# A change to a kernel

A Trainium2 kernel in raw Bass. Each change is traced through the code before it is run; then its result is given, and at the end why.

## The inputs

From the reference program:

~~~python
kernel_name = 'mk_macaron_d2_jaxref_r4_19f759'
~~~

The reference program's inputs, by name, type and shape:

~~~text
L0_attn_hidden_states: float32 [2, 2048, 256]
L0_attn_Wq: float32 [256, 256]
L0_attn_bq: float32 [256]
L0_attn_Wk: float32 [256, 256]
L0_attn_bk: float32 [256]
L0_attn_Wv: float32 [256, 256]
L0_attn_bv: float32 [256]
L0_attn_W1: float32 [256, 256]
L0_attn_b1: float32 [256]
L0_attn_W2: float32 [256, 16]
L0_attn_b2: float32 [16]
L0_ffn_wg: float32 [256, 8]
L0_ffn_W: float32 [8, 256, 256]
L0_ffn_b: float32 [8, 256]
L1_attn_W_in: float32 [256, 256]
L1_attn_b_in: float32 [256]
L1_attn_W_out: float32 [256, 256]
L1_attn_b_out: float32 [256]
L1_attn_decay: float32 []
L1_attn_mix: float32 []
L1_ffn_Wg: float32 [256, 8]
L1_ffn_bg: float32 [8]
L1_ffn_W1: float32 [8, 256, 256]
L1_ffn_b1: float32 [8, 256]
L1_ffn_W2: float32 [8, 256, 256]
L1_ffn_b2: float32 [8, 256]
~~~

## The kernel

This version passes the check below. Parts that the changes do not touch are left out, as marked.

~~~python
from contextlib import ExitStack
import numpy as np
import concourse.bass as bass
from concourse import mybir
ALU = mybir.AluOpType
ACT = mybir.ActivationFunctionType
AX_X = mybir.AxisListType.X
F32 = mybir.dt.float32
BF16 = mybir.dt.bfloat16
I32 = mybir.dt.int32
F32R = mybir.dt.float32r
P = 128
B, S = 2, 2048
D = 256
KD = D // P
T = B * S
NT = T // P
TB = S // P
E = 8
CAP = T // E
NJ0 = T // P
NJ1 = 40
RW = D + 3
REGION = T + P
SPARE = E * REGION
GROUP = 8
TOKEN_CUTS = ((0, 4), (4, 8), (8, 16), (16, 24), (24, 32))
H = 16
DH = D // H
BANK = 512
LN_EPS = 1e-5
STD_EPS = 1e-6
NORM_MIN = 1e-4
PHASES = ("moe0", "attn", "moe0", "moe1", "mixer", "moe1")
VC = 2 * DH + 2
VP = 3 * VC
RING = 6
LAG = 2
STAGE_FLOATS = 31232
KEPT = (4 * KD + 1) * E * D
ROUNDED = 3 * 2 * D
COLUMNS = 4
RING_X = 5
AHEAD = 5
ACT_KT = (1, 4, 6, 9, 11, 14)
class Queue:
    def __init__(self, eng, sem):
        self.eng, self.sem, self.n, self.seen = eng, sem, 0, {}
    def wait(self, *ticks):
        for tick in ticks:
            if tick is None:
                continue
            if isinstance(tick, list):
                self.wait(*tick)
                continue
            sem, value = tick
            if self.seen.get(sem.name, 0) < value:
                self.eng.wait_ge(sem, value)
                self.seen[sem.name] = value
    def done(self, instruction):
        instruction.then_inc(self.sem, 1)
        self.n += 1
        return (self.sem, self.n)
    def last(self):
        return (self.sem, self.n) if self.n else None
class Transfers:
    def __init__(self, queue, sems):
        self.queue, self.sems, self.count, self.i = queue, sems, [0] * len(sems), 0
    def start(self, issue):
        k = self.i % len(self.sems)
        self.i += 1
        self.queue.wait((self.sems[k], self.count[k]) if self.count[k] else None)
        issue().then_inc(self.sems[k], 16)
        self.count[k] += 16
        return (self.sems[k], self.count[k])
    def all(self):
        return [(s, c) for s, c in zip(self.sems, self.count) if c]
def program(nc, a, out):
    with ExitStack() as ctx:
        build(nc, ctx, a, out)
def build(nc, ctx, a, out):
    def sb(name, shape, dt=F32):
        return ctx.enter_context(nc.sbuf_tensor(name, shape, dt))
    def sem(name):
        return ctx.enter_context(nc.semaphore(name))
    pe = Queue(nc.tensor, sem("pe_done"))
    dve = Queue(nc.vector, sem("dve_done"))
    act = Queue(nc.scalar, sem("act_done"))
# ... lines 89 to 93 left out
    gathers = Transfers(pool, [sem(f"gather{i}") for i in range(8)])
    def load(dst, src, *after):
        sp.wait(*after)
        return loads.start(lambda: nc.sync.dma_start(dst, src))
    def store(dst, src, *after):
        sp.wait(*after)
        return stores.start(lambda: nc.sync.dma_start(dst, src))
    dram = lambda name, rows, width: nc.dram_tensor(name, [rows, width], F32, kind="Internal").ap()
    empty0 = dram("moe0_empty_slots", T, RW)
# ... lines 103 to 105 left out
    bias_parts = nc.dram_tensor("bias_parts", [2, 3, E * D], BF16, kind="Internal").ap()
    zq_rows = nc.dram_tensor("q_rows", [B * H, S], F32, kind="Internal").ap()
    X = sb("residual", [P, NT, D])
    XN = sb("normed", [P, NT, RW])
    XTR = sb("normed_T", [P, 3, 2, KD, P])
    STATS = sb("ln_stats", [P, 8, 6])
    MV = sb("ln_mean_var", [P, NT, 2])
    SD = sb("ln_std", [P, NT])
    RSTD = sb("ln_rstd", [P, NT])
    SHIFTS = sb("ln_shift", [P, NT])
    LG, SC, TMP = (sb(n, [P, E, GROUP]) for n in ("logits", "score", "route_tmp"))
    CHOSEN = sb("chosen_bf", [P, E, GROUP + 1], BF16)
    POS = sb("position", [P, 2, E, GROUP + 1])
    sm = {n: sb("r_" + n, [P, NT]) for n in ("max", "rank", "den", "gate", "keep", "slot")}
    SLOT = sb("slot_of_token", [P, NT], I32)
    CE = sb("tile_counts", [P, 4, E])
    LE = sb("tile_cmp", [P, 3, NJ1, E])
    GAPS = LE[:, :, :, :].rearrange("p i j e -> p (i j e)")[:, 0:NT * E].rearrange("p (t e) -> p t e", t=NT)
    TJ = sb("tile_f", [P, 4, NJ1])
    EXI = sb("tile_columns", [P, NJ1], I32)
    ROWI = sb("tile_row", [P, NJ1], I32)
    PADI = sb("pad_rows", [P, E], I32)
    PAD = sb("pad_source", [P, RW - 1 + E])
    IDENT = sb("identity", [P, P])
    UTRI = sb("upper_bf", [P, P], BF16)
    ONESB = sb("ones_bf", [P, P], BF16)
    ONESF = sb("ones_f", [P, P])
    HALF = sb("half_col", [P, 1])
    EPS = sb("eps", [P, 2])
    REV = sb("rank_of_expert", [P, E])
    REGCOL = sb("expert_region", [P, E])
    JROW = sb("tile_spare_row", [P, 2, NJ1])
    M128 = sb("tile_start", [P, NT])
    JCOL = sb("tile_index", [P, NJ1])
    SCH = sb("key_scale", [P, TB, H])
# ... lines 141 to 143 left out
    BIAS = sb("top1_biases", [P, 2, E * D // P])
    BIAS3 = sb("top1_bias_parts", [P, 2, 3, E * D // P], BF16)
    psum = [ctx.enter_context(nc.psum_tensor(f"bank{i}", [P, BANK], F32)) for i in range(8)]
    bank_free = [None] * 8
    turn = [0]
    def take_bank(choice=range(6)):
        choice = list(choice)
        b = choice[turn[0] % len(choice)]
        turn[0] += 1
        pe.wait(bank_free[b])
        return b
    stage_memory = ExitStack()
    stage_count = [0]
    def renew(floats):
        stage_memory.close()
        stage_count[0] += 1
        whole = stage_memory.enter_context(nc.sbuf_tensor(f"stage{stage_count[0]}", [P, floats], F32))
        used = [0]
        def part(n, parts=P):
            used[0] += n
            assert used[0] <= floats, (used[0], floats)
            return whole[0:parts, used[0] - n:used[0]]
        return part
    x_rows = a["x"].rearrange("(t p) d -> p t d", p=P)
    x_ready = [None] * NT
    for lo, hi in TOKEN_CUTS:
        tick = load(X[:, lo:hi, :], x_rows[:, lo:hi, :])
# ... lines 171 to 205 left out
    def make_empty(EMPTY):
        pool.wait(pool.done(nc.gpsimd.memset(EMPTY, 0.0)))
        emptied = pool.done(io(number(EMPTY), [[P, NT]], T, 1))
        st["empty0"] = [store(tiles(by_slot[e]), EMPTY[:, e * CAP // P:(e + 1) * CAP // P, :], emptied) for e in range(E)]
    empty_made, spares_made = [], []
    def fill_scratch(EMPTY, *after):
        st["y_free"] = [store(tiles(y_rows[0:T, :]), EMPTY[:, :, 0:D], *after)]
        for n in range(2):
            pool.wait(biases_in[n])
            for i in range(3):
                pool.wait(pool.done(nc.gpsimd.tensor_copy(BIAS3[:, n, i, :], BIAS[:, n, :])))
                if i < 2:
                    pool.wait(pool.done(nc.gpsimd.tensor_tensor(BIAS[:, n, :], BIAS[:, n, :], BIAS3[:, n, i, :], ALU.subtract)))
            bias_split.append(store(bias_parts[n].rearrange("i (p c) -> p i c", p=P), BIAS3[:, n, :, :], pool.last()))
    def fill_spares(EMPTY, part, parts):
        cut = slice(part * NT // parts, (part + 1) * NT // parts)
        empty_made.append(store(tiles(empty0)[:, cut, :], EMPTY[:, cut, :]))
        if part:
            return
        spares = EMPTY[:, E:E + NJ1 - NT, :]
        spares_made.append(store(tiles(slots1[SPARE:SPARE + (NJ1 - NT) * P, :]), spares))
    st = {
        "xn_free": [],
        "empty0": None,
        "slots_free": [],
        "y_free": [],
        "arena_free": [],
        "xtr_free": [None] * 3,
    }
    def everything():
        return [q.last() for q in (pe, dve, act, pool)] + loads.all() + stores.all() + scatters.all() + gathers.all()
    def empty_slots():
        sp.wait(st["slots_free"], empty_made)
        st["empty0"] = stores.start(lambda: nc.sync.dma_start(by_slot, empty0.rearrange("(e r) d -> e r d", e=E)))
    x_pending = [None] * NT
    def current(t):
        if x_pending[t] is not None:
            update, x_pending[t] = x_pending[t], None
            update()
        return x_ready[t]
    def statistics(g):
        ticks = []
        for t in g:
            dve.wait(current(t), bn_free[t % 8])
            ticks.append(dve.done(nc.vector.bn_stats(STATS[:, t % 8, :], X[:, t, :])))
            if len(ticks) == 8 or t == g[-1]:
                for u, tick in zip(g[g.index(t) + 1 - len(ticks):], ticks):
                    dve.wait(tick)
                    bn_free[u % 8] = done = dve.done(nc.vector.bn_aggr(MV[:, u, :], STATS[:, u % 8, :]))
                ticks = []
        return done
    def scales(g, done):
        lo, hi = g[0], g[-1] + 1
        act.wait(done, consts)
        dve.wait(act.done(nc.scalar.activation(SD[:, lo:hi], MV[:, lo:hi, 1], ACT.Sqrt, bias=EPS[:, 0:1])))
        dve.wait(dve.done(nc.vector.reciprocal(RSTD[:, lo:hi], SD[:, lo:hi])))
        return dve.done(nc.vector.scalar_tensor_tensor(out=SHIFTS[:, lo:hi], in0=MV[:, lo:hi, 0], scalar=-1.0,
                                                       in1=RSTD[:, lo:hi], op0=ALU.mult, op1=ALU.mult))
    def normalise(t, dst, ready):
        act.wait(ready, x_ready[t])
        return act.done(nc.scalar.activation(dst, X[:, t, :], ACT.Identity, bias=SHIFTS[:, t:t + 1],
                                             scale=RSTD[:, t:t + 1]))
    def layernorm(tiles, dest):
        cuts = [0] + list(range(4, len(tiles), 8)) + [len(tiles)]
        groups = [tiles[lo:hi] for lo, hi in zip(cuts, cuts[1:])]
        ready = scales(groups[0], statistics(groups[0]))
        for i, g in enumerate(groups):
            following = groups[i + 1] if i + 1 < len(groups) else None
            done = statistics(following) if following else None
            for n, t in enumerate(g):
                if n == len(g) - 2 and following:
                    next_ready = scales(following, done)
                yield t, normalise(t, dest(t), ready)
            ready = next_ready if following else None
    bn_free = [None] * 8
    exps_free = [None]
    def route(kind, WG, part):
# ... lines 283 to 286 left out
        normed, evacuated, logits_made = [None] * NT, {}, {}
        slots = slots0 if kind == "moe0" else slots1
        dve.wait(consts)
        LT = part(3 * 2 * P, E).rearrange("e (r n) -> e r n", r=3)
        by_expert, lt_ready, lt_free = {}, {}, [None] * 3
        def logits(pair):
            slot = pair % 3
            b = by_expert[pair] = take_bank()
            pe.wait(evacuated[pair])
            for k in range(KD):
                ins = nc.tensor.matmul(psum[b][0:E, 0:2 * P], WG[:, k, :],
                                       XTR[:, slot, :, :, :].rearrange("p i k c -> p (i k c)")[:, k * 2 * P:(k + 1) * 2 * P],
                                       start=(k == 0), stop=(k == KD - 1))
            st["xtr_free"][slot] = lt_ready[pair] = pe.done(ins)
        def turn_logits(pair):
            slot, b = pair % 3, by_expert[pair]
            act.wait(lt_ready[pair], lt_free[slot], st["arena_free"])
            bank_free[b] = act.done(nc.scalar.activation(LT[:, slot, :], psum[b][0:E, 0:2 * P], ACT.Copy))
            group = 2 * pair // GROUP
            bank = 6 + group % 2
            pe.wait(bank_free[b], bank_free[bank])
            for i in range(2):
                t = (2 * pair + i) % GROUP
                ins = nc.tensor.transpose(psum[bank][:, t * E:(t + 1) * E], LT[:, slot, i * P:(i + 1) * P], IDENT[0:E, 0:E])
            lt_free[slot] = logits_made[group] = pe.done(ins)
        def step(ins):
            dve.wait(dve.done(ins))
        def place(group):
# ... lines 315 to 354 left out
            slots_ready = dve.last()
            pool.wait(slots_ready, numbered, st["slots_free"], st["empty0"] if kind == "moe0" else None)
            pool.wait(normed[hi - 1])
            nc.gpsimd.tensor_copy(XN[:, lo:hi, D + 1], MV[:, lo:hi, 0])
            pool.wait(pool.done(nc.gpsimd.tensor_copy(XN[:, lo:hi, D + 2], SD[:, lo:hi])))
            for t in range(lo, hi):
                pool.wait(normed[t])
# ... lines 362 to 364 left out
        def turn(pair):
            b = turned_bank[pair] = take_bank()
            pe.wait(normed[2 * pair + 1])
            for i in range(2):
                for k in range(KD):
                    ins = nc.tensor.transpose(psum[b][:, (2 * k + i) * P:(2 * k + i + 1) * P],
                                              XN[:, 2 * pair + i, k * P:(k + 1) * P], IDENT[:, :])
            turned[pair] = pe.done(ins)
        def take_turned(pair):
            b = turned_bank[pair]
            act.wait(turned[pair], st["xtr_free"][pair % 3])
            evacuated[pair] = bank_free[b] = act.done(nc.scalar.activation(
                XTR[:, pair % 3, :, :, :].rearrange("p i k c -> p (i k c)"), psum[b][:, :], ACT.Copy))
        def after_pair(pair):
            if 0 <= pair - LAG < NT // 2:
                take_turned(pair - LAG)
            if 0 <= pair - LAG - 1 < NT // 2:
                logits(pair - LAG - 1)
            if 0 <= pair - LAG - 2 < NT // 2:
                turn_logits(pair - LAG - 2)
                if 2 * (pair - LAG - 1) % GROUP == 0:
                    place(2 * (pair - LAG - 1) // GROUP - 1)
        pads_from = []
        turned, turned_bank = {}, {}
        for t, tick in layernorm(list(range(NT)), lambda t: XN[:, t, 0:D]):
# ... lines 390 to 437 left out
    def return_rows(YS_tile, number_of, *after, to=y_rows):
        pool.wait(*after, st["y_free"])
        return gathers.start(lambda: nc.gpsimd.indirect_dma_start(
            out=to, out_offset=bass.IndirectOffsetOnAxis(ap=number_of, axis=0), in_=YS_tile, in_offset=None))
    def add_rows(scale):
        back = gathers.all() + weights1
        last = []
        for lo, hi in TOKEN_CUTS:
# ... lines 446 to 448 left out
                def update(t=t, got=got):
                    dve.wait(got)
                    x_ready[t] = dve.done(nc.vector.scalar_tensor_tensor(
                        out=X[:, t, :], in0=XN[:, t, 0:D], scalar=scale(t), in1=X[:, t, :], op0=ALU.mult, op1=ALU.add))
                x_pending[t] = update
        st["y_free"] = last
        st["xn_free"] = []
    def add_all(tiles=range(NT)):
        for t in tiles:
            current(t)
    def moe0(before_moe1):
        first_time = not empty_made
        part = renew(STAGE_FLOATS if first_time else STAGE_FLOATS - KEPT)
        ring = 3
        WT = part(KD * E * D).rearrange("p (k e f) -> p k e f", k=KD, e=E)
        BB = part(E * D).rearrange("p (e f) -> p e f", e=E)
        XS = part(RING_X * 2 * RW).rearrange("p (r i d) -> p r i d", r=RING_X, i=2)
        XST = part(ring * 2 * D).rearrange("p (r i k c) -> p r i k c", r=ring, i=2, k=KD)
        YS = part(ring * 2 * D).rearrange("p (r i d) -> p r i d", r=ring, i=2)
        if first_time:
            EMPTY = part(NT * RW).rearrange("p (t d) -> p t d", d=RW)
            make_empty(EMPTY)
        weights = [load(WT[:, k, :, :], a["w0t"][:, k * P:(k + 1) * P, :].rearrange("e p f -> p e f"), st["arena_free"])
                   for k in range(KD)]
        weights.append(load(BB[:, :, :], a["b0"].partition_broadcast(P)))
        if st["empty0"] is None:
            empty_slots()
        scattered, gate_ready = route("moe0", WG0, part)
        if first_time:
            fill_scratch(EMPTY, act.last())
        st["empty0"] = None
        xs_free, xst_free, ys_free = [None] * RING_X, [None] * ring, [None] * ring
        n_pairs = NJ0 // 2
        xs_ready, xst_ready = {}, {}
        def fetch(j):
            xs_ready[j] = load(XS[:, j % RING_X, :, :], tiles(by_slot[2 * j * P // CAP, 2 * j * P % CAP:2 * j * P % CAP + 2 * P, :]), scattered,
                               xs_free[j % RING_X])
        def turn_pair(j):
            b = take_bank()
            pe.wait(xs_ready[j])
            for i in range(2):
                for k in range(KD):
                    ins = nc.tensor.transpose(psum[b][:, (2 * i + k) * P:(2 * i + k + 1) * P],
                                              XS[:, j % RING_X, i, k * P:(k + 1) * P], IDENT[:, :])
            pe.done(ins)
            act.wait(pe.last(), xst_free[j % ring], st["arena_free"])
            xst_ready[j] = bank_free[b] = act.done(nc.scalar.activation(
                XST[:, j % ring, :, :, :].rearrange("p i k c -> p (i k c)"), psum[b][:, :], ACT.Copy))
# ... lines 497 to 532 left out
    WEIGHT_PARTS = [(n, k) for n in range(2) for k in range(KD)]
    def keep_weights1():
        stage_memory.close()
        for name in ("hi", "lo"):
            for n in range(2):
                kept[name, n] = sb(f"w{n + 1}_{name}", [P, KD, E * D], F32R)
        for n in range(2):
            kept["bias", n] = sb(f"b{n + 1}_parts", [3, E * D], BF16)
        ctx.callback(stage_memory.close)
    weights1_raw = lambda n, k: XN[:, :, :].rearrange("p t d -> p (t d)")[:, (KD * n + k) * E * D:(KD * n + k + 1) * E * D]
    def load_weights1(n, k, scattered):
        weights1_in[n, k] = load(weights1_raw(n, k).rearrange("p (e f) -> p e f", e=E),
                                 a["w1" if n == 0 else "w2"][:, k * P:(k + 1) * P, :].rearrange("e p f -> p e f"),
                                 scattered)
        if k == 0:
            weights1.append(load(kept["bias", n][:, :], bias_parts[n], bias_split, st["arena_free"]))
    def split_weights1(n, k):
        raw, hi, lo = weights1_raw(n, k), kept["hi", n][:, k, :], kept["lo", n][:, k, :]
        act.wait(weights1_in[n, k], st["arena_free"])
        dve.wait(act.done(nc.scalar.activation(hi, raw, ACT.Copy)), st["arena_free"])
        weights1.append(dve.done(nc.vector.tensor_tensor(lo, raw, hi.bitcast(F32), ALU.subtract)))
    def moe1(to_out):
        part = renew(STAGE_FLOATS - KEPT - 4 * ROUNDED)
        ring = 3
        stage_sb = lambda name: stage_memory.enter_context(
            nc.sbuf_tensor(f"{name}{stage_count[0]}", [P, 2, ring, 2, KD, P], F32R))
        XS = part(RING_X * 2 * RW).rearrange("p (r i d) -> p r i d", r=RING_X, i=2)
        XST, HT = stage_sb("rows_T"), stage_sb("hidden_T")
        HS = part(ring * 2 * D).rearrange("p (r i d) -> p r i d", r=ring, i=2)
        YS = part(ring * 2 * D).rearrange("p (r i d) -> p r i d", r=ring, i=2)
        weights = weights1
        rings_free = st["arena_free"]
        scattered, tiles_ready = route("moe1", WG1, part)
        n_pairs = NJ1 // 2
        free = {n: [None] * RING_X for n in ("xs", "xst", "hs", "ht", "ys")}
# ... lines 568 to 571 left out
        def fetch(j):
            sp.wait(tiles_ready)
            ready["xs"][j] = []
            for i in range(2):
                row = nc.sync.value_load(ROWI[0:1, 2 * j + i:2 * j + i + 1], min_val=0, max_val=SPARE + (NJ1 - NT - 1) * P)
                ready["xs"][j].append(load(XS[:, j % RING_X, i, :], slots1[bass.ds(row, P), :], scattered, spares_made,
                                           free["xs"][j % RING_X], rings_free))
        def turn_pair(j, src, dst, SRC, DST):
# ... lines 580 to 587 left out
            if src != "xs":
                free[src][r] = turned
            act.wait(turned, free[dst][r])
            hi, lo = (DST[:, n, r, :, :, :].rearrange("p i k c -> p (i k c)") for n in range(2))
            rounded = act.done(nc.scalar.activation(hi, psum[b][:, :], ACT.Copy))
            dve.wait(rounded, free[dst][r])
            ready[dst][j] = bank_free[b] = dve.done(nc.vector.tensor_tensor(lo, psum[b][:, :], hi.bitcast(F32), ALU.subtract))
        def read_columns(t):
            pe.wait(tiles_ready)
            _, columns = nc.values_load_multi_w_load_instructions(
                EXI[0:1, t:t + COLUMNS], engines=(mybir.EngineType.PE,), min_val=0, max_val=(E - 1) * D,
                skip_runtime_bounds_check_because="route() takes the smaller of it and E - 1 before it multiplies by D")
            column.update(zip(range(t, t + COLUMNS), columns))
# ... lines 601 to 616 left out
        def first(j):
            b = layer(j, XST, 0, "xst")
            act.wait(pe.last(), free["hs"][j % ring])
            ready["hs"][j] = bank_free[b] = act.done(nc.scalar.activation(
                HS[:, j % ring, :, :].rearrange("p i d -> p (i d)"), psum[b][:, :], ACT.Gelu))
        def second(j):
            b = layer(j, HT, 1, "ht")
            ys = YS[:, j % ring, :, :]
            if to_out:
                dve.wait(ready["xs"][j], free["ys"][j % ring])
                for i in range(2):
                    xs = XS[:, j % RING_X, i, :]
# ... lines 629 to 633 left out
            else:
                dve.wait(pe.last(), free["ys"][j % ring])
                bank_free[b] = dve.done(nc.vector.tensor_copy(ys.rearrange("p i d -> p (i d)"), psum[b][:, :]))
            free["ys"][j % ring] = free["xs"][j % RING_X] = [
# ... lines 638 to 656 left out
    LNR = XTR[:, :, :, :, :].rearrange("p r i k c -> p r i (k c)")
    def turn_pair_of(pair, normed):
        slot = pair % 3
        act.wait(st["xtr_free"][slot])
        tick = [normed(i) for i in range(2)][-1]
        b = take_bank() if pair < TB // 2 else 6 + pair % 2
        pe.wait(tick, consts, bank_free[b])
        for i in range(2):
            for k in range(KD):
                ins = nc.tensor.transpose(psum[b][:, (2 * k + i) * P:(2 * k + i + 1) * P],
                                          LNR[:, slot, i, k * P:(k + 1) * P], IDENT[:, :])
        st["xtr_free"][slot] = pe.done(ins)
        return b, pe.last()
    def take_pair(pair, turned, XT):
        b, tick = turned
        at = 2 * (pair % (TB // 2)) * P
        act.wait(tick)
        bank_free[b] = act.done(nc.scalar.activation(
            XT[:, :, at:at + 2 * P], psum[b][:, :].rearrange("p (k c) -> p k c", k=KD), ACT.Copy))
        return bank_free[b]
    def transposed(XT, xt_free):
        act.wait(xt_free, st["xn_free"])
        normed = layernorm(list(range(TB)), lambda t: LNR[:, t // 2 % 3, t % 2, :])
        turned = {}
        for pair in range(TB // 2 + LAG):
            if pair < TB // 2:
                turned[pair] = turn_pair_of(pair, lambda i: next(normed)[1])
            if pair >= LAG:
                reached = range(((KD - 1) * S + 2 * (pair - LAG + 1) * P) // RW + 1)
                add_all(reached)
                act.wait([x_ready[t] for t in reached])
                tick = take_pair(pair - LAG, turned[pair - LAG], XT)
        add_all()
        act.wait([x_ready[t] for t in range(NT)])
        return tick
    def attention():
        xn = XN[:, :, :].rearrange("p t d -> p (t d)")
        XT = xn[:, 0:4096].rearrange("p (k n) -> p k n", k=KD)
        PT = xn[:, 4096:6144].rearrange("p (r m n) -> p r m n", r=2, m=KD)
        GT = xn[:, 6144:8192].rearrange("p (r m n) -> p r m n", r=2, m=KD)
        part = renew(STAGE_FLOATS)
        VOP_F = part(TB * H * VP // 2)
        VOP = VOP_F.bitcast(BF16).rearrange("p (t h c) -> p t h c", t=TB, h=H)
        signs_flat = part(RING * S // 2)
        SG = signs_flat.bitcast(BF16).rearrange("p (r n) -> p r n", r=RING)
        U = signs_flat[:, 0:2 * 4 * H * VC].rearrange("p (r t h c) -> p r t h c", r=2, t=4, h=H)
        QB = part(2 * S).rearrange("p (r n) -> p r n", r=2)
        Z = QB[0:H, :, :]
        HM = VOP_F[:, 0:2 * H * D].rearrange("p (s h l d) -> p s h l d", s=2, h=H, l=S // P)
        OS = part(S)
        QTM = part(TB * H).rearrange("p (t h) -> p t h", t=TB)
        KTM = part(TB * H).rearrange("p (t h) -> p t h", t=TB)
        NKT = part(TB * H).rearrange("p (t h) -> p t h", t=TB)
        A = part(2 * TB * VC).rearrange("p (r t c) -> p r t c", r=2, t=TB)
        BQK = A[:, 0, :, :].rearrange("p t c -> p (t c)")[:, 0:2 * D].rearrange("p (s d) -> p s d", s=2)
        N1 = part(2 * TB).rearrange("p (r t) -> p r t", r=2)
        N2 = part(2 * TB).rearrange("p (r t) -> p r t", r=2)
        CT = part(TB * DH).rearrange("p (t d) -> p t d", t=TB)
        WATT = {n: part(KD * D).rearrange("p (k n) -> p k n", k=KD) for n in ("wq", "wk", "wv", "wp1")}
        WP2 = part(KD * H).rearrange("p (k n) -> p k n", k=KD)
        BP1 = part(KD)
        BP2 = part(1, H)
        BVB = part(D)
        ROW = part(2 * D).rearrange("p (s d) -> p s d", s=2)
        MEANS = part(KD)
        MB = part(KD * P).rearrange("p (k c) -> p k c", k=KD)
        ZST = part(2 * 4 * 6, H).rearrange("p (s c x) -> p s c x", s=2, c=4)
        ZMV = part(2 * 2, H).rearrange("p (s x) -> p s x", s=2)
        ZS = part(3, H)
        TOT = part(H * 2 * DH, 1)
        CB = part(H, VP)
        free = st["arena_free"]
        wt = []
        for n in ("wq", "wk", "wv", "wp1"):
            wt.append(load(WATT[n], a[n].rearrange("(k p) n -> p k n", p=P), free))
        wt.append(load(WP2, a["wp2"].rearrange("(k p) n -> p k n", p=P), free))
        wt.append(load(BP1, a["bp1"], free))
        wt.append(load(BP2, a["bp2"], free))
        wt.append(load(BVB, a["bv"].partition_broadcast(P), free))
        pool.wait(free)
        cb_zero = pool.done(nc.gpsimd.memset(CB, 0.0))
        qb_ready, head_done = {}, {}
        pe_tile = {}
        sign_made = {}
        bank_of = lambda hh, c: (4 * hh + c) % 6
        evac = {}
        os_free, a_free, ct_free = [None], [[None], [None]], [None]
        prep_done = [None]
        next_turned = {}
        def turn_next(step, hh):
            pair = hh - (H - 1 - TB // 2) + TB // 2
            if hh >= H or not TB // 2 <= pair < TB:
                return
            if step == 0:
                act.wait(next_turned["xt_free"])
                next_turned["at"] = turn_pair_of(pair, lambda i: normalise(2 * pair + i, LNR[:, pair % 3, i, :], next_turned["ready"]))
            if step == 1:
                next_turned["tick"] = take_pair(pair, next_turned["at"], XT)
        def prepare(batch):
            bias_rows = [load(BQK[:, n, :], a[name].partition_broadcast(P), free, pool.last())
                         for n, name in enumerate(("bq", "bk"))]
            if batch == 0:
                xt = transposed(XT, pe.last())
            else:
                xt = next_turned["tick"]
            for q in (pe, dve, act):
                q.wait(wt, free)
            dve.wait(xt)
            dve.wait(dve.done(nc.vector.tensor_reduce(MEANS, XT[:, :, :], AX_X, ALU.add)))
            for k in range(KD):
                mb = dve.done(nc.vector.tensor_scalar(MB[:, k, :], ONESF[:, :], MEANS[:, k:k + 1], 1.0 / S,
                                                      ALU.mult, ALU.mult))
            z_ready = {}
            nchunk = S // BANK
            pt_free, gt_free = [None, None], [None, None]
            steps = [(s, c) for s in range(2) for c in range(nchunk)]
            pt_ready, gt_ready = {}, {}
            vop_read = pe.last()
            z_free = [sign_made.get(k) for k in list(sign_made)[-16:]]
            by_head = {}
            def project(s):
                W = WATT["wq"] if s == 0 else WATT["wk"]
                dve.wait(bias_rows, vop_read)
                for l in range(0, S // P, 2):
                    b = take_bank()
                    for i in range(2):
                        for k in range(KD):
                            tokens = XT[:, k, :].rearrange("p (n l) -> p l n", l=S // P)[:, l + i, :]
                            ins = nc.tensor.matmul(psum[b][:, i * D:(i + 1) * D], tokens, W[:, k, :],
                                                   start=(k == 0), stop=(k == KD - 1))
                    dve.wait(pe.done(ins))
                    bank_free[b] = by_head[s] = dve.done(nc.vector.tensor_tensor(
                        HM[:, s, :, l:l + 2, :].rearrange("p h l d -> p l h d"),
                        psum[b][:, :].rearrange("p (l h d) -> p l h d", l=2, h=H),
                        BQK[:, s, :].rearrange("p (h d) -> p h d", h=H).unsqueeze(1).broadcast_to([P, 2, H, DH]), ALU.add))
            def turn_rows(i):
                s, c = steps[i]
                pe.wait(by_head[s])
                for half in range(2):
                    b = take_bank()
                    for j in range(2):
                        row = HM[:, s, 4 * c + 2 * half + j, :, :].rearrange("p l d -> p (l d)")
                        for k in range(KD):
                            ins = nc.tensor.transpose(psum[b][:, (2 * k + j) * P:(2 * k + j + 1) * P],
                                                      row[:, k * P:(k + 1) * P], IDENT[:, :])
                    act.wait(pe.done(ins), pt_free[i % 2])
                    bank_free[b] = pt_ready[i] = act.done(nc.scalar.activation(
                        PT[:, i % 2, :, half * 2 * P:(half + 1) * 2 * P],
                        psum[b][:, :].rearrange("p (k c) -> p k c", k=KD), ACT.Copy))
            def hidden(i):
                pe.wait(pt_ready[i])
                for m in range(KD):
                    b = take_bank()
                    for k in range(KD):
                        ins = nc.tensor.matmul(psum[b][:, :], WATT["wp1"][:, k, m * P:(m + 1) * P], PT[:, i % 2, k, :],
                                               start=(k == 0), stop=(k == KD - 1))
                    act.wait(pe.done(ins), gt_free[i % 2])
                    bank_free[b] = gt_ready[i] = act.done(nc.scalar.activation(
                        GT[:, i % 2, m, :], psum[b][:, :], ACT.Gelu, bias=BP1[:, m:m + 1]))
                pt_free[i % 2] = pe.last()
            def score(i):
                s, c = steps[i]
                pe.wait(gt_ready[i])
                b = take_bank()
                for k in range(KD):
                    ins = nc.tensor.matmul(psum[b][0:H, :], WP2[:, k, :], GT[:, i % 2, k, :],
                                           start=(k == 0), stop=(k == KD - 1))
                gt_free[i % 2] = pe.done(ins)
                dve.wait(pe.last(), z_free)
                bank_free[b] = dve.done(nc.vector.tensor_scalar(Z[:, s, c * BANK:(c + 1) * BANK], psum[b][0:H, :],
                                                                BP2[:, 0:1], None, ALU.add))
                dve.wait(bank_free[b])
                z_ready[s] = dve.done(nc.vector.bn_stats(ZST[:, s, c, :], Z[:, s, c * BANK:(c + 1) * BANK]))
            u_free, v_made = [[None], [None]], {}
            def values(g):
# ... lines 832 to 838 left out
                            ins = nc.tensor.matmul(psum[b][:, i * D:(i + 1) * D], XT[:, k, t * P:(t + 1) * P], WATT["wv"][:, k, :],
                                                   start=(k == 0), stop=(k == KD - 1))
# ... lines 841 to 854 left out
            for k in range(KD):
                ins = nc.tensor.matmul(psum[b][:, 0:D], MB[:, k, :], WATT["wv"][:, k, :], start=(k == 0), stop=(k == KD - 1))
            dve.wait(pe.done(ins))
            bank_free[b] = dve.done(nc.vector.tensor_tensor(ROW[:, 1, :], psum[b][:, 0:D], BVB, ALU.add))
            dve.wait(bank_free[b])
            dve.wait(dve.done(nc.vector.tensor_tensor(ROW[:, 0, :], BVB, ROW[:, 1, :], ALU.subtract)))
            dve.wait(dve.done(nc.vector.tensor_scalar(ROW[:, 1, :], ROW[:, 0, :], 2.0, None, ALU.mult)))
            row_ready = dve.last()
            project(1)
            for i in range(len(steps) + 2):
                if i < len(steps):
                    turn_rows(i)
                if 0 <= i - 1 < len(steps):
                    hidden(i - 1)
                if 0 <= i - 2 < len(steps):
                    score(i - 2)
            rows_read = pe.last()
            dve.wait(z_ready[0], z_ready[1])
            for s in range(2):
                mv = dve.done(nc.vector.bn_aggr(ZMV[:, s, :], ZST[:, s, :, :].rearrange("p c x -> p (c x)")))
            dve.wait(mv)
# ... lines 876 to 948 left out
        def spread_q(hh, info):
            last = [sign_made[k] for k in sign_made if hh - 2 >= 0 and k // TB == hh - 2]
            act_dve = last + (info["z_read"] if hh % H < 2 else [])
            qb_ready[hh] = load(QB[:, hh % 2, :], zq_rows[hh, :].partition_broadcast(P), info["q_stored"], act_dve)
        def sign_tile(hh, kt, info):
            g = hh * TB + kt
            h = hh % H
            after = [qb_ready[hh], pe_tile.get(g - RING)]
            if kt in ACT_KT:
                act.wait(after, info["nkt"], info["parts"])
                sign_made[g] = act.done(nc.scalar.activation(SG[:, g % RING, :], QB[:, hh % 2, :], ACT.Sign,
                                                             bias=NKT[:, kt, h:h + 1]))
            else:
                dve.wait(after, info["nkt"], info["parts"])
                sign_made[g] = dve.done(nc.vector.tensor_scalar(SG[:, g % RING, :], QB[:, hh % 2, :], KTM[:, kt, h:h + 1],
                                                                0.5, ALU.is_gt, ALU.subtract))
        def accumulate(hh, kt, chunks, info):
            g = hh * TB + kt
            pe.wait(sign_made[g], info["parts"])
            for c in chunks:
                b = bank_of(hh, c)
                if kt == 0:
                    pe.wait(bank_free[b])
                ins = nc.tensor.matmul(psum[b][0:VP, :], VOP[:, kt, hh % H, :], SG[:, g % RING, c * BANK:(c + 1) * BANK],
                                       start=(kt == 0), stop=(kt == TB - 1))
            if chunks[-1] == 3:
                pe_tile[g] = pe.done(ins)
        def evacuate(hh, info):
            for c in range(4):
                b = bank_of(hh, c)
                act.wait(pe_tile[hh * TB + TB - 1], os_free[0], info["cb"])
                evac[hh, c] = bank_free[b] = act.done(nc.scalar.activation(
                    OS[0:VP, c * BANK:(c + 1) * BANK], psum[b][0:VP, :], ACT.Identity, bias=CB[:, hh % H:hh % H + 1]))
        turned, summed = {}, {}
        def turn_back(hh, c):
            b = 6 + c % 2
            pe.wait(evac[hh, c], bank_free[b])
            for i in range(4):
                ins = nc.tensor.transpose(psum[b][:, i * VP:(i + 1) * VP], OS[0:VP, (4 * c + i) * P:(4 * c + i + 1) * P],
                                          IDENT[0:VP, 0:VP])
            turned[hh, c] = pe.done(ins)
            if c == 3:
                os_free[0] = turned[hh, c]
        def sum_parts(hh, c):
            b = 6 + c % 2
            dve.wait(turned[hh, c], a_free[hh % 2])
            summed[hh, c] = bank_free[b] = dve.done(nc.vector.tensor_reduce(
                A[:, hh % 2, 4 * c:4 * c + 4, :],
                psum[b][:, 0:4 * VP].rearrange("p (i n c) -> p i c n", i=4, n=3), AX_X, ALU.add))
        norm = {}
        def norm_first(hh):
            r = hh % 2
            pool.wait(summed[hh, 3])
            q = QTM[:, :, hh % H]
            pool.wait(pool.done(nc.gpsimd.tensor_tensor(N1[:, r, :], A[:, r, :, 2 * DH], q, ALU.mult)))
            norm[hh] = pool.done(nc.gpsimd.tensor_tensor(N2[:, r, :], N1[:, r, :], A[:, r, :, 2 * DH + 1], ALU.subtract))
            pool.wait(pool.done(nc.gpsimd.tensor_tensor(CT, A[:, r, :, 0:DH], q.unsqueeze(2).broadcast_to([P, TB, DH]),
                                                        ALU.mult)))
            pool.wait(pool.done(nc.gpsimd.tensor_tensor(CT, CT, A[:, r, :, DH:2 * DH], ALU.subtract)))
        def norm_second(hh):
            r = hh % 2
            dve.wait(norm[hh])
            dve.wait(dve.done(nc.vector.tensor_scalar(N2[:, r, :], N2[:, r, :], NORM_MIN, None, ALU.max)))
            norm[hh] = dve.done(nc.vector.reciprocal(N1[:, r, :], N2[:, r, :]))
        def add_context(hh):
            r, batch, h = hh % 2, hh // H, hh % H
            pool.wait(norm[hh])
            pool.wait(pool.done(nc.gpsimd.tensor_tensor(CT, CT, N1[:, r, :].unsqueeze(2).broadcast_to([P, TB, DH]), ALU.mult)))
            x = X[:, batch * TB:(batch + 1) * TB, h * DH:(h + 1) * DH]
            a_free[r] = [pool.done(nc.gpsimd.tensor_tensor(x, x, CT, ALU.add))]
            pool.wait(a_free[r])
        def after_head(hh, kt):
            if kt in (6, 8, 10, 12):
                turn_back(hh, (kt - 6) // 2)
            if kt in (7, 9, 11, 13):
                sum_parts(hh, (kt - 7) // 2)
            if kt == 13:
                norm_first(hh)
            if kt == 15:
                norm_second(hh)
                add_context(hh)
# ... lines 1030 to 1059 left out
    def mixer():
        part = renew(STAGE_FLOATS - KEPT)
# ... lines 1062 to 1065 left out
        XT = ring(BANK + 1)
        OLD, INP, HT, STATE = ring(BANK), ring(BANK), ring(BANK), ring(BANK)
        WIN = part(KD * D).rearrange("p (k n) -> p k n", k=KD)
        WOUT = part(KD * D).rearrange("p (k n) -> p k n", k=KD)
        BIN = part(KD)
        BOUT = part(D)
        SCAL = part(3)
        TMPO = part(2 * 2 * D).rearrange("p (r i d) -> p r i d", r=2, i=2)
        free = st["arena_free"]
        wt = [load(WIN, a["win_t"].rearrange("(k p) n -> p k n", p=P), free),
# ... lines 1076 to 1079 left out
              load(SCAL[:, 1:2], a["mix"].partition_broadcast(P), free)]
        pool.wait(wt)
        scal = pool.done(nc.gpsimd.tensor_scalar(SCAL[:, 2:3], SCAL[:, 1:2], -1.0, 1.0, ALU.mult, ALU.add))
        xt_free, old_free, inp_free, ht_free, state_free = ([None] * r2 for _ in range(5))
        tmp_free = [None] * 2
        turned, xt_ready, state_ready, edge = {}, {}, {}, {}
        def dest(t):
            act.wait(st["xtr_free"][t // 2 % 3])
            return LNR[:, t // 2 % 3, t % 2, :]
        normed = layernorm(list(range(NT)), dest)
        def turn(c):
            for pair in range(c * tc // 2, (c + 1) * tc // 2):
                for _ in range(2):
                    _, tick = next(normed)
                b = take_bank(range(8))
                pe.wait(tick, consts)
                for i in range(2):
                    for k in range(KD):
                        ins = nc.tensor.transpose(psum[b][:, (2 * k + i) * P:(2 * k + i + 1) * P],
                                                  LNR[:, pair % 3, i, k * P:(k + 1) * P], IDENT[:, :])
                st["xtr_free"][pair % 3] = pe.done(ins)
                turned[pair] = b, pe.last()
        def take_turned(c):
            r = c % r2
            act.wait(xt_free[r], free)
            if c % per_batch:
                act.wait(xt_ready[c - 1])
# ... lines 1107 to 1110 left out
            for n in range(tc // 2):
                b, tick = turned[c * tc // 2 + n]
                act.wait(tick)
                xt_ready[c] = bank_free[b] = act.done(nc.scalar.activation(
                    XT[:, r, :, 1 + 2 * n * P:1 + 2 * (n + 1) * P], psum[b][:, :].rearrange("p (k c) -> p k c", k=KD), ACT.Copy))
        def mix(c):
            r = c % r2
            act.wait(old_free[r], scal, edge[c], xt_ready[c])
            old = act.done(nc.scalar.activation(OLD[:, r, :, :], XT[:, r, :, 0:BANK], ACT.Copy, scale=SCAL[:, 2:3]))
            dve.wait(old, inp_free[r])
            old_free[r] = dve.done(nc.vector.scalar_tensor_tensor(
                out=INP[:, r, :, :], in0=XT[:, r, :, 1:BANK + 1], scalar=SCAL[:, 1:2], in1=OLD[:, r, :, :],
                op0=ALU.mult, op1=ALU.add))
            xt_free[r] = [old_free[r], old, edge.get(c + 1)]
        def scan(c):
            r = c % r2
            pe.wait(old_free[r], wt)
            scanned = []
            for m in range(KD):
# ... lines 1130 to 1141 left out
        def put(c):
            r = c % r2
            pe.wait(state_ready[c])
            for n in range(tc // 2):
# ... lines 1146 to 1157 left out
                tmp_free[o] = pool.done(nc.gpsimd.tensor_tensor(X[:, t:t + 2, :], X[:, t:t + 2, :], TMPO[:, o, :, :], ALU.add))
                x_ready[t] = x_ready[t + 1] = tmp_free[o]
            state_free[r] = pe.last()
        for c in range(n_chunks + 2):
# ... lines 1162 to 1167 left out
                mix(c)
            if 0 <= c - 2:
                put(c - 2)
        st["xn_free"] = [x for x in x_ready]
    for n, phase in enumerate(PHASES):
        if phase == "moe0":
            if PHASES[n + 1] == "moe1":
                keep_weights1()
            moe0(PHASES[n + 1:n + 2] == ("moe1",))
        elif phase == "moe1":
            moe1(n == len(PHASES) - 1)
        else:
            {"attn": attention, "mixer": mixer}[phase]()
        st["arena_free"] = everything()
    if PHASES[-1] != "moe1":
      add_all()
      o_rows = out[0:T, :].rearrange("(t p) d -> p t d", p=P)
      for g in range(4):
        store(o_rows[:, 8 * g:8 * g + 8, :], X[:, 8 * g:8 * g + 8, :], [x_ready[t] for t in range(8 * g, 8 * g + 8)])
    sp.wait(stores.all(), loads.all())
    pool.wait(scatters.all(), gathers.all())
def kernel(**inputs):
    import concourse.bacc as bacc
    from concourse.bass_utils import run_bass_kernel_spmd
    given = {n: np.asarray(v) for n, v in inputs.items()}
    column = lambda v: np.ascontiguousarray(v.reshape(KD, P).T)
    arrays = {
        "x": given["L0_attn_hidden_states"].reshape(T, D),
        "wg0": given["L0_ffn_wg"], "w0t": np.ascontiguousarray(given["L0_ffn_W"].transpose(0, 2, 1)),
        "b0": given["L0_ffn_b"],
        "wq": given["L0_attn_Wq"], "wk": given["L0_attn_Wk"], "wv": given["L0_attn_Wv"], "wp1": given["L0_attn_W1"],
        "wp2": given["L0_attn_W2"], "bq": given["L0_attn_bq"], "bk": given["L0_attn_bk"],
        "bp1": column(given["L0_attn_b1"]), "bp2": given["L0_attn_b2"].reshape(H, 1), "bv": given["L0_attn_bv"],
        "wg1": given["L1_ffn_Wg"], "bg1": given["L1_ffn_bg"], "w1": given["L1_ffn_W1"], "w2": given["L1_ffn_W2"],
        "b1": given["L1_ffn_b1"].reshape(1, E * D), "b2": given["L1_ffn_b2"].reshape(1, E * D),
        "win_t": np.ascontiguousarray(given["L1_attn_W_in"].T), "bin": column(given["L1_attn_b_in"]),
        "wout_t": np.ascontiguousarray(given["L1_attn_W_out"].T), "bout": given["L1_attn_b_out"],
        "decay": given["L1_attn_decay"].reshape(1), "mix": given["L1_attn_mix"].reshape(1),
    }
    nc = bacc.Bacc("TRN2", target_bir_lowering=False, num_devices=1)
    arrays = {n: np.ascontiguousarray(v) for n, v in arrays.items()}
    aps = {n: nc.dram_tensor("in_" + n, v.shape, mybir.dt.from_np(v.dtype), kind="ExternalInput").ap()
           for n, v in arrays.items()}
    out = nc.dram_tensor("out_tokens", [T + NJ1 * P, D], F32, kind="ExternalOutput").ap()
    program(nc, aps, out)
    r = run_bass_kernel_spmd(nc, [{"in_" + n: v for n, v in arrays.items()}], core_ids=[0])
    return r.results[0]["out_tokens"][:T].reshape(B, S, D)
~~~

## The check

Each version is built for the chip and then run in the instruction-level simulator with its race detector on. The run must end, and the outputs must be finite and agree with the reference within bounds. A version can fail by a data race, a semaphore race, a deadlock, NaN or inf, wrong values, a read of memory that it has not written, or a refusal by the build. The simulator fills memory that was never written with NaN and refuses most reads of bytes that still belong to an earlier tile. The race detector takes semaphore waits and drains, with what follows from them, as order. Queue order serves between TensorE's matmuls and transposes, except in the row-tile case below; on another engine it does not order a compute instruction's write after an earlier compute instruction's read, whatever the distance. It also counts as data races, when nothing orders them, two engines on one PSUM bank and 32-partition quadrant, reads included; two matmuls from different row tiles of one tiling mode into one bank and quadrant; and two Pool instructions in which different Q7 cores both read or both write the same 16 partitions, the cores being counted from each operand's start partition. A wait on an engine's compute instruction covers its earlier compute instructions. Most reads of SBUF or PSUM bytes last written under another tensor's name are refused, padding included.

## Change 1, to the kernel above

~~~diff
--- before.py
+++ after.py
@@ -36,7 +36,7 @@
 VP = 3 * VC
 RING = 6
 LAG = 2
-STAGE_FLOATS = 31232
+STAGE_FLOATS = 31744
 KEPT = (4 * KD + 1) * E * D
 ROUNDED = 3 * 2 * D
 COLUMNS = 4
@@ -471,8 +471,6 @@
         weights = [load(WT[:, k, :, :], a["w0t"][:, k * P:(k + 1) * P, :].rearrange("e p f -> p e f"), st["arena_free"])
                    for k in range(KD)]
         weights.append(load(BB[:, :, :], a["b0"].partition_broadcast(P)))
-        if st["empty0"] is None:
-            empty_slots()
         scattered, gate_ready = route("moe0", WG0, part)
         if first_time:
             fill_scratch(EMPTY, act.last())
@@ -692,9 +690,11 @@
     def attention():
         xn = XN[:, :, :].rearrange("p t d -> p (t d)")
         XT = xn[:, 0:4096].rearrange("p (k n) -> p k n", k=KD)
-        PT = xn[:, 4096:6144].rearrange("p (r m n) -> p r m n", r=2, m=KD)
+        OS = xn[:, 4096:4096 + S]
         GT = xn[:, 6144:8192].rearrange("p (r m n) -> p r m n", r=2, m=KD)
-        part = renew(STAGE_FLOATS)
+        part = renew(STAGE_FLOATS - 2 * KD * D - 2 * KD * BANK)
+        W1R = stage_memory.enter_context(nc.sbuf_tensor("hidden_weights", [P, 2, KD, D], F32R))
+        PT = stage_memory.enter_context(nc.sbuf_tensor("q_or_k_T", [P, 2, KD, BANK], F32R))
         VOP_F = part(TB * H * VP // 2)
         VOP = VOP_F.bitcast(BF16).rearrange("p (t h c) -> p t h c", t=TB, h=H)
         signs_flat = part(RING * S // 2)
@@ -703,7 +703,6 @@
         QB = part(2 * S).rearrange("p (r n) -> p r n", r=2)
         Z = QB[0:H, :, :]
         HM = VOP_F[:, 0:2 * H * D].rearrange("p (s h l d) -> p s h l d", s=2, h=H, l=S // P)
-        OS = part(S)
         QTM = part(TB * H).rearrange("p (t h) -> p t h", t=TB)
         KTM = part(TB * H).rearrange("p (t h) -> p t h", t=TB)
         NKT = part(TB * H).rearrange("p (t h) -> p t h", t=TB)
@@ -712,7 +711,8 @@
         N1 = part(2 * TB).rearrange("p (r t) -> p r t", r=2)
         N2 = part(2 * TB).rearrange("p (r t) -> p r t", r=2)
         CT = part(TB * DH).rearrange("p (t d) -> p t d", t=TB)
-        WATT = {n: part(KD * D).rearrange("p (k n) -> p k n", k=KD) for n in ("wq", "wk", "wv", "wp1")}
+        WATT = {n: part(KD * D).rearrange("p (k n) -> p k n", k=KD) for n in ("wq", "wk", "wv")}
+        WATT["wp1"] = OS[:, 0:KD * D].rearrange("p (k n) -> p k n", k=KD)
         WP2 = part(KD * H).rearrange("p (k n) -> p k n", k=KD)
         BP1 = part(KD)
         BP2 = part(1, H)
@@ -727,7 +727,7 @@
         CB = part(H, VP)
         free = st["arena_free"]
         wt = []
-        for n in ("wq", "wk", "wv", "wp1"):
+        for n in ("wq", "wk", "wv"):
             wt.append(load(WATT[n], a[n].rearrange("(k p) n -> p k n", p=P), free))
         wt.append(load(WP2, a["wp2"].rearrange("(k p) n -> p k n", p=P), free))
         wt.append(load(BP1, a["bp1"], free))
@@ -735,13 +735,12 @@
         wt.append(load(BVB, a["bv"].partition_broadcast(P), free))
         pool.wait(free)
         cb_zero = pool.done(nc.gpsimd.memset(CB, 0.0))
-        qb_ready, head_done = {}, {}
+        qb_ready = {}
         pe_tile = {}
         sign_made = {}
         bank_of = lambda hh, c: (4 * hh + c) % 6
         evac = {}
-        os_free, a_free, ct_free = [None], [[None], [None]], [None]
-        prep_done = [None]
+        os_free, a_free = [None], [[None], [None]]
         next_turned = {}
         def turn_next(step, hh):
             pair = hh - (H - 1 - TB // 2) + TB // 2
@@ -757,6 +756,11 @@
                          for n, name in enumerate(("bq", "bk"))]
             if batch == 0:
                 xt = transposed(XT, pe.last())
+                weights_in = load(WATT["wp1"], a["wp1"].rearrange("(k p) n -> p k n", p=P), act.last())
+                act.wait(weights_in)
+                hi = act.done(nc.scalar.activation(W1R[:, 0, :, :], WATT["wp1"], ACT.Copy))
+                dve.wait(hi)
+                pe.wait(dve.done(nc.vector.tensor_tensor(W1R[:, 1, :, :], WATT["wp1"], W1R[:, 0, :, :].bitcast(F32), ALU.subtract)))
             else:
                 xt = next_turned["tick"]
             for q in (pe, dve, act):
@@ -768,7 +772,7 @@
                                                       ALU.mult, ALU.mult))
             z_ready = {}
             nchunk = S // BANK
-            pt_free, gt_free = [None, None], [None, None]
+            pt_free, gt_free = [None], [None, None]
             steps = [(s, c) for s in range(2) for c in range(nchunk)]
             pt_ready, gt_ready = {}, {}
             vop_read = pe.last()
@@ -799,21 +803,23 @@
                         for k in range(KD):
                             ins = nc.tensor.transpose(psum[b][:, (2 * k + j) * P:(2 * k + j + 1) * P],
                                                       row[:, k * P:(k + 1) * P], IDENT[:, :])
-                    act.wait(pe.done(ins), pt_free[i % 2])
-                    bank_free[b] = pt_ready[i] = act.done(nc.scalar.activation(
-                        PT[:, i % 2, :, half * 2 * P:(half + 1) * 2 * P],
-                        psum[b][:, :].rearrange("p (k c) -> p k c", k=KD), ACT.Copy))
+                    rows = psum[b][:, :].rearrange("p (k c) -> p k c", k=KD)
+                    hi, lo = (PT[:, n, :, half * 2 * P:(half + 1) * 2 * P] for n in range(2))
+                    act.wait(pe.done(ins), pt_free[0])
+                    dve.wait(act.done(nc.scalar.activation(hi, rows, ACT.Copy)), pt_free[0])
+                    bank_free[b] = pt_ready[i] = dve.done(nc.vector.tensor_tensor(lo, rows, hi.bitcast(F32), ALU.subtract))
             def hidden(i):
                 pe.wait(pt_ready[i])
                 for m in range(KD):
                     b = take_bank()
                     for k in range(KD):
-                        ins = nc.tensor.matmul(psum[b][:, :], WATT["wp1"][:, k, m * P:(m + 1) * P], PT[:, i % 2, k, :],
-                                               start=(k == 0), stop=(k == KD - 1))
+                        for n, (w, x) in enumerate(((0, 0), (0, 1), (1, 0))):
+                            ins = nc.tensor.matmul(psum[b][:, :], W1R[:, w, k, m * P:(m + 1) * P], PT[:, x, k, :],
+                                                   start=(k == 0 and n == 0), stop=(k == KD - 1 and n == 2))
                     act.wait(pe.done(ins), gt_free[i % 2])
                     bank_free[b] = gt_ready[i] = act.done(nc.scalar.activation(
                         GT[:, i % 2, m, :], psum[b][:, :], ACT.Gelu, bias=BP1[:, m:m + 1]))
-                pt_free[i % 2] = pe.last()
+                pt_free[0] = pe.last()
             def score(i):
                 s, c = steps[i]
                 pe.wait(gt_ready[i])
@@ -1171,19 +1177,15 @@
         st["xn_free"] = [x for x in x_ready]
     for n, phase in enumerate(PHASES):
         if phase == "moe0":
-            if PHASES[n + 1] == "moe1":
+            before_moe1 = PHASES[n + 1] == "moe1"
+            if before_moe1:
                 keep_weights1()
-            moe0(PHASES[n + 1:n + 2] == ("moe1",))
+            moe0(before_moe1)
         elif phase == "moe1":
             moe1(n == len(PHASES) - 1)
         else:
             {"attn": attention, "mixer": mixer}[phase]()
         st["arena_free"] = everything()
-    if PHASES[-1] != "moe1":
-      add_all()
-      o_rows = out[0:T, :].rearrange("(t p) d -> p t d", p=P)
-      for g in range(4):
-        store(o_rows[:, 8 * g:8 * g + 8, :], X[:, 8 * g:8 * g + 8, :], [x_ready[t] for t in range(8 * g, 8 * g + 8)])
     sp.wait(stores.all(), loads.all())
     pool.wait(scatters.all(), gathers.all())
 def kernel(**inputs):
~~~

### Trace

1. The hunks, in order.
 - `STAGE_FLOATS` goes from 31232 to 31744.
 - `moe0` loses `if st["empty0"] is None: empty_slots()`.
 - `attention`: `OS` moves to `xn[:, 4096:6144]`, where `PT` was. `W1R` and `PT` become F32R tensors of their own, and the arena shrinks by 1024 + 2048 floats.
 - The `part(S)` for `OS` goes. `WATT["wp1"]` becomes `OS[:, 0:512]` and leaves the first load loop.
 - Unused names are dropped: `head_done`, `ct_free`, `prep_done`.
 - `prepare(0)` loads wp1 after `transposed`, behind `act.last()`, then ACT and DVE split it into `W1R`.
 - `pt_free` has one entry. `turn_rows` writes hi (ACT) and lo (DVE) into `PT[:, n, ...]`, with no `i % 2`.
 - `hidden` makes three F32R products per k.
 - The phase loop computes `before_moe1` separately, and the final store for other phase lists goes.

2. Arena size. VOP_F 13056, signs 6144, QB 4096, three of 256 = 768, A 1088, N1 and N2 64, CT 256, three weights 1536, WP2 32, BP1 2, BP2 1, BVB 256, ROW 512, MEANS 2, MB 256, ZST 48, ZMV 4, ZS 3, TOT 512, CB 16. The sum is 28652, and the arena is 31744 - 3072 = 28672. It fits with 20 floats left.

3. Whole SBUF. The printed fixed tensors come to about 21217 floats: X 8192, XN 8288, XTR 1536, LE 960, and the small ones 2241. With 31744 that is 52961 floats, or 211844 bytes. The Trainium skill's SBUF page gives about 208 KiB usable. That leaves about 1,000 bytes for the tensors of lines 141 to 143, which are left out. The total is tight and cannot be closed exactly, but nothing printed exceeds it.

4. The removed `empty_slots()`. Does the second `moe0` still get fresh slots? The first sets `st["empty0"]` in `make_empty`, and it is reset to `None` afterwards. `empty_slots` stays defined but has no printed caller now, and neither does `fill_spares`. Lines 1030 to 1059 and 497 to 532 are left out and may hold the calls. Those lines decide this, so it stays open.

5. Operands. `W1R` hi is an ACT write from SBUF, and lo is a DVE subtract of two SBUF operands that both start at partition 0. In `turn_rows` lo reads one PSUM input and one SBUF input, which respects the limit of one PSUM tensor input on VectorE. The bank is read by ACT, then by DVE after `act.done`, so the two do not collide. The matmul pairs F32R with F32R, as `moe1` prepares its operands. The start flag is set only at k=0, n=0 and the stop flag only at k=1, n=2: one group of six products. This closes.

6. The wp1 load: who last uses `xn[4096:4608]`? XN has rows of 259 floats. Row 15 is 3885..4143, row 16 is 4144..4402, row 17 is 4403..4661. An `update` from `add_rows` reads `XN[:, t, 0:D]` on DVE, so the updates of tiles 16 and 17 read 4144..4399 and 4403..4658. When are they issued? In `transposed`, `layernorm` covers tiles 0 to 15 only. The last trip is pair = 9: `reached = range((2048 + 8*256)//259 + 1)` = range(16), tiles 0 to 15. Then `take_pair(7)` issues the last ACT instruction. Only after it come `add_all()`, which emits updates 16 to 31 on DVE, and `act.wait([x_ready[t] ...])`.

7. What does `act.last()` give? It gives the tick of the last `act.done`, the activation in `take_pair(7)`. The `act.wait` behind it increments nothing, so the tick does not cover it. SP's other waits are on `free`, taken at the end of `moe0`, on `pool.last()` and on load semaphores. None of these waits on DVE updates 16 and 17. If those updates are pending at this point, which the `reached` logic is built for, the wp1 DMA may write their bytes while or before DVE reads them. The call of `add_rows` in `moe0` is left out, so this rests partly on an unseen line.

8. The rest of the wp1 chain. ACT waits for `weights_in`. DVE waits for hi, which follows it. PE waits for lo. The later ACT writes of `OS` in `evacuate` come after PE work that follows these reads. Arena reuse for `W1R` is covered because SP waited for `free` before loading. This part closes.

9. `PT` with one buffer. Question: can `turn_rows(1)` write `PT` before `hidden(0)` has read it? The printed loop is unchanged:
 - i = 0: `turn_rows(0)`. ACT and DVE write both halves of hi and lo, `pt_free[0]` is None, and `pt_ready[0]` is a DVE tick.
 - i = 1: `turn_rows(1)` first, then `hidden(0)`. `act.wait(pe.done(ins), pt_free[0])` sees `pt_free[0]` still None, because only `hidden` sets it. The PE tick it waits for is that of the chunk 1 transposes, issued before any matmul of `hidden(0)`. ACT then overwrites `PT[:, 0, :, 0:256]` and DVE overwrites `PT[:, 1, ...]`.
 - `hidden(0)` waits for `pt_ready[0]` only, then reads all of `PT`.

 Does a bank wait order them? `take_bank` in `hidden(0)` waits on the release of the bank it takes, six turns back in the rotation. The two banks of `turn_rows(1)` are the two turns just before, so their releases are not awaited there.

10. A middle trip: at i = 4, `turn_rows(4)` waits for `pt_free[0]` from `hidden(2)`, issued at i = 3. `hidden(3)`, which must read chunk 3, comes after `turn_rows(4)`. The overwrite again has no order against that read. The same holds up to i = 7, where `turn_rows(7)` precedes `hidden(6)`. Only `hidden(7)` at i = 8 has no later writer. In the old code, `PT[:, i % 2, ...]` and `pt_free[i % 2]` kept neighbouring chunks apart. Now seven of eight chunks are exposed, and the data would also be the wrong chunk where the write comes first.

11. `GT` keeps `i % 2` and its free ticks, so it closes. The phase loop change is harmless: `PHASES[n + 1]` exists for both "moe0" entries, and the same boolean is passed. The final store was not reached, since the last phase is "moe1".

12. Weighing. The single `PT` written one step ahead of its reader is fully printed and unordered on every schedule: ACT and DVE write while PE reads. The wp1 load against updates 16 and 17 comes earlier and is very likely too, and it is the same kind of fault. Wrong values would follow, but the race detector should report the unordered accesses first. The space total and the slot refill are lesser risks. The forecast is a data race in `attention`.

Verdict before the run: it fails with a data race (chance of passing: 3 in 100).

### Result

The version failed with a data race.

~~~text
RaceCondition: Single-core race (core 0)
WRITE(normed) without proper synchronization with prior op READ(normed) which is DVE instruction #191, but this WRITE is only synchronized with DVE instructions through #190. The current op is SDMA packets on HWDGE queue of SP (qSPDynamicHW) engines 0,1,2,3,4,5,6,7,8,9,10,11,12,13,14,15 (#63 on engine 0).
Prior Instruction I-1585 : DVE TensorScalarPtr wait:S[load8]>=48 out=[dt.float32@residual_set+4096:[[8192, 128], [1, 256]]] in=[dt.float32@normed_set+4144:[[8288, 128], [1, 256]], dt.float32@r_gate_set+16:[[32, 128], [1, 1]], dt.float32@residual_set+4096:[[8192, 128], [1, 256]]] op0=AluOpType.mult reverse0=False op1=AluOpType.add reverse1=False apply_transpose=False is_tensor_scalar_addr=False is_scalar_tensor_tensor=True is_tensor_tensor_scan=False negate_second_output=False  update:S[dve_done]++1
Current Instruction I-1619 :  SP DMACopy wait:S[act_done]>=113 out=[dt.float32@normed_set+4096:[[8288, 128], [256, 2], [1, 256]]] in=[dt.float32@in_wp1_set:[[256, 128], [32768, 2], [1, 256]]] queue=qSPDynamicHW mode=Copy oob_is_err=True cce_op=AluOpType.bypass single_packet=False ant_dge_precooked=True  update:S[load7]+=16
~~~

## Trying a fix

Steps 6 and 7 found it: DVE #191, I-1585, reads tile 16 from normed+4144; SP's wp1 copy, I-1619, writes from 4096, covered only through #190. SP must await the final update. Step 9's `PT` overwrite is separate and needs `hidden(i - 1)` before `turn_rows(i)`.

~~~diff
--- before.py
+++ after.py
@@ -757,5 +757,5 @@
             if batch == 0:
                 xt = transposed(XT, pe.last())
-                weights_in = load(WATT["wp1"], a["wp1"].rearrange("(k p) n -> p k n", p=P), act.last())
+                weights_in = load(WATT["wp1"], a["wp1"].rearrange("(k p) n -> p k n", p=P), act.last(), dve.last())
                 act.wait(weights_in)
                 hi = act.done(nc.scalar.activation(W1R[:, 0, :, :], WATT["wp1"], ACT.Copy))
@@ -869,8 +869,8 @@
             project(1)
             for i in range(len(steps) + 2):
+                if 0 <= i - 1 < len(steps):
+                    hidden(i - 1)
                 if i < len(steps):
                     turn_rows(i)
-                if 0 <= i - 1 < len(steps):
-                    hidden(i - 1)
                 if 0 <= i - 2 < len(steps):
                     score(i - 2)
~~~

`dve.last()` follows `add_all()` and covers updates 16 to 31. With `hidden(i - 1)` first, `pt_free[0]` holds the reader's tick before either half is overwritten; `GT` keeps its two buffers. Each wait still names earlier work, so no deadlock is expected. No memory is added. The main risk is the removed `empty_slots()` call: if left-out lines hold no other caller, the second `moe0` likely sees stale slots. A pass is likely. Chance of passing: 80 in 100.

The patched version passed the check.

The pass confirms the two edits together; neither was run alone, and the patched version was not run on a chip. The patch cures the wp1 fault, with slightly more order than needed: "SP must await the final update" is too strong, since of the updates that `add_all()` emits only those of tiles 16 and 17 read bytes that the load writes. With `hidden(i - 1)` first, the transposes of `turn_rows(i)` no longer go ahead of it. The forecast's doubt about `empty_slots()` was a guess at left-out lines.

## Why change 1 failed

The deciding code rule is that `act.last()` returns the tick of the last `act.done`; a later `act.wait` adds nothing to it. Before the change wp1 had its own arena part, loaded behind `free`, and ACT wrote `PT` in those XN columns behind its wait for every `x_ready`.

A chip can be harmed. The Trainium skill's architecture page says engines run in parallel and only semaphores order them, so the weights can replace rows before DVE adds them.

The trace in hindsight. The forecast before the first run was right. Steps 6 and 7 decided it and hold. The space sums (28652, 211844) recount correctly. Step 12 put the single `PT` first; the message names the wp1 pair, and shows that the update of tile 16, whose pending state step 7 had to assume, was indeed issued too late for `act.last()` to cover. No run reported the `PT` fault of steps 9 and 10; the printed loop shows it, and the patch mended it along with the other. Steps 3, 4 and 7 leaned on left-out lines. The failing version was built and run, which settles the space doubt; the message settles that the DMA had no order after the update. The patched version passed without the `empty_slots()` call in `moe0`, so the removal in step 4 did not fail this check.

To carry over. When a DMA is given a buffer inside memory with deferred readers, check that it waits for something that covers those readers, such as their own ticks, the tick of a later compute instruction on their engine, or the tick of an instruction issued after its queue had waited for them. A bare wait on a queue does not move that queue's `last()`.
